# A change to a kernel

A Trainium2 kernel in raw Bass. Each change is traced through the code before it is run; then its result is given, and at the end why.

## The inputs

From the reference program:

~~~python
kernel_name = 'mk_adaln_ffn_d1_seqx_r4_4a0a41'
~~~

The reference program's inputs, by name, type and shape:

~~~text
x: float32 [2, 1024, 256]
cond_1024: float32 [2, 256]
L0_cond_Wx: float32 [256, 256]
L0_cond_Wh: float32 [256, 256]
L0_cond_b: float32 [256]
L0_ffn_gate_w: float32 [8, 256]
L0_ffn_wg: float32 [8, 1024, 256]
L0_ffn_wu: float32 [8, 1024, 256]
L0_ffn_wd: float32 [8, 256, 1024]
~~~

## The kernel

This version passes the check below. Parts that the changes do not touch are left out, as marked.

~~~python
from contextlib import ExitStack
import concourse.bass as bass
from concourse import mybir
F32 = mybir.dt.float32
F16 = mybir.dt.float16
I32 = mybir.dt.int32
ALU = mybir.AluOpType
ACT = mybir.ActivationFunctionType
AX = mybir.AxisListType
P = 128
# ... lines 11 to 23 stand in the diff
def build(nc, xT, x, h0T, wx, wh, bias, gateT, w_all, tok0, out):
    B, T, D = x.shape
    H = wh.shape[0]
    E = gateT.shape[2]
    KC = H // P
    TOK = B * T
    STEPS = P // B
    NBLK = T // STEPS
    PAIRS = NBLK // 2
    WIN = 2 * STEPS
    WCOL = w_all.shape[2]
    INNER = WCOL // (3 * KC)
# ... lines 36 to 41 stand in the diff
    RING = 4
    REGION = TOK + P
    ROW = 2 * H
    ROWP = H + PAD
    WINDOW = 2 * E
    FQ = 2 * (NBLK - FIRST)
    LEAST = FQ + 4
    QMAX = FQ + 2 * TOK // P + E - 1
    NQ = QMAX + 2 * WINDOW
# ... lines 51 to 57 stand in the diff
    with ExitStack() as ctx:
        def sb(name, shape, dt):
            return ctx.enter_context(nc.sbuf_tensor(name, shape, dt))
        def ps(name, shape, dt):
            return ctx.enter_context(nc.psum_tensor(name, shape, dt))
        def sem(name):
            return ctx.enter_context(nc.semaphore(name))
        w_hi = sb("w_hi", [P, E, WCOL], F16)
        w_lo = sb("w_lo", [P, E, WCOL], F16)
        w_hi_cols = w_hi[:].rearrange("p e c -> p (e c)")
        w_lo_cols = w_lo[:].rearrange("p e c -> p (e c)")
        ident32 = sb("ident32", [P, P], F32)
        ident16 = sb("ident16", [P, P], F16)
        tri = sb("tri", [P, P], F16)
        all1 = sb("all1", [P, P], F16)
        wx_sb = sb("wx_sb", [P, 2, H], F32)
        wh_hi = sb("wh_hi", [P, 2, H], F16)
        wh_lo = sb("wh_lo", [P, 2, H], F16)
        b_sb = sb("b_sb", [1, H], F32)
        ones = sb("ones", [1, STEPS], F32)
        h0 = sb("h0", [P, 2, B], F32)
        hi = sb("hi", [P, 2, 2, P], F16)
        lo = sb("lo", [P, 2, 2, P], F16)
        xt = sb("xt", [P, 2, 2, P], F32)
        gate_hi = sb("gate_hi", [P, 2, E], F16)
        gate_lo = sb("gate_lo", [P, 2, E], F16)
        rev = sb("rev", [P, E], F32)
        base = sb("base", [P, E], F32)
        seen = sb("seen", [P, 2, E], F16)
# ... lines 87 to 91 left out
        chosen = sb("chosen", [P, E], F16)
        rank = sb("rank", [P, E], F32)
        st = sb("st", [P, 8], F32)
# ... lines 95 to 97 left out
        rows16 = rows[:, :, 0:H].bitcast(F16)
        meta = rows[:, :, H:H + 2]
# ... lines 100 to 103 left out
        cut, at = {}, 0
        for name, n in dict(cmp=P, cnt=E, full=E, new=E, upto=E, step=E, had=E + 1, place=1, floor=1, qi=1, left=1,
                            ej=WINDOW, sj=WINDOW, gj=WINDOW, irow=WINDOW, qrow=NBLK, frow=NBLK, tri8=E * E).items():
            cut[name] = small[0:1, at:at + n]
            at += n
        cmp, cnt, full, new, upto, step_e, had, place, floor, qi, left, ej, sj, gj, irow, qrow, frow, tri8 = cut.values()
        qi, left = qi.bitcast(I32), left.bitcast(I32)
        tri8 = tri8.rearrange("p (a b) -> p a b", a=E)
        xrow = sb("xrow", [P, ROWP], F32)
        xrow16 = xrow[:, 0:H].bitcast(F16)
        xrow_meta = xrow[:, H:H + 2]
        x_T = sb("x_T", [P, 2 * KC, P], F16)
        meta_in = sb("meta_in", [P, 2], F32)
        place_now = sb("place_now", [P, 1], I32)
        weight_now = sb("weight_now", [P, 1], F32)
# ... lines 119 to 126 stand in the diff
        bank = [ps(f"bank{n}", [P, 512], F32) for n in range(8)]
        xw = bank[0:2]
        h32 = bank[2]
        p_y = bank[6]
        misc = bank[7]
        p_x = misc[:, 0:ROW // 2].bitcast(F16)
        p_rows = p_x
# ... lines 134 to 141 stand in the diff
        s_c = sem("consts_vector")
        s_cp = sem("consts_pool")
        s_padc = sem("pad_made")
# ... lines 145 to 158 left out
        s_ch = sem("chunk_hi")
        s_cl = sem("chunk_lo")
# ... lines 161 to 164 left out
        s_xtp = sem("tile_turned")
        s_xt = sem("tile_T")
        s_g = sem("gate_done")
# ... lines 168 to 174 stand in the diff
        s_mt = sem("meta_moved")
        s_y = sem("y_ready")
        s_scat = sem("y_added")
# ... lines 178 to 183 left out
        def is0(v):
            return isinstance(v, int) and v == 0
        def entry(eng, which, q):
            a = queue[0:1, which, q:q + 1] if isinstance(q, int) else queue[0:1, which, bass.ds(q, 1)]
# ... lines 188 to 196 stand in the diff
                        last=blk == NBLK - 1)
        def tiles_last(eng):
            eng.wait_ge(s_up, UP * (NBLK - UP_FROM + 1) + 1)
            return tiles_left(eng)
        @block.sync
        def _(sp):
            sp.dma_start(wh_sb, wh.rearrange("(k p) n -> p k n", p=P)).then_inc(s_w, 16)
            sp.dma_start(wx_sb[:], wx.rearrange("(k p) n -> p k n", p=P)).then_inc(s_w, 16)
            sp.dma_start(b_sb[:], bias).then_inc(s_w, 16)
            sp.dma_start(h0[:], h0T).then_inc(s_w, 16)
            sp.dma_start(gate_sb, gateT).then_inc(s_w, 16)
            sp.dma_start(tok[:], tok0).then_inc(s_w, 16)
            for i in range(2):
                sp.dma_start(xt[:, i], xT[:, :, i * P:(i + 1) * P]).then_inc(s_x[i], 16)
            def load_x(blk, i):
                sp.wait_ge(s_xw, blk + 1)
                sp.dma_start(xt[:, i], xT[:, :, bass.ds((blk + 2) * P, P)]).then_inc(s_x[i], 16)
            def load_tile(q):
                if not is0(q):
                    sp.wait_ge(s_xtp, q)
                    sp.wait_ge(s_mt, 3 * q - 2)
                row = entry(sp, 1, q)
                sp.dma_start(xrow[:], rows_dram[bass.ds(row, P), :]).then_inc(s_xrow, 16)
            def load_tile_a(blk):
                sp.wait_ge(s_up, UP * (blk - UP_FROM + 1))
                sp.wait_ge(s_sc, scattered)
                sp.reg_add(scattered, scattered, 32)
                load_tile(2 * (blk + 1 - FIRST))
            scattered = sp.alloc_register("scattered_count")
            sp.reg_mov(scattered, 32 * (FIRST - 1))
# ... lines 227 to 237 stand in the diff
            for n in range(WINDOW):
# ... lines 239 to 245 stand in the diff
                for i in range(2):
                    load_tile(2 * (pr * 2 + i - FIRST) + 1)
                    load_x(pr * 2 + i, i)
                    load_tile_a(pr * 2 + i)
            for i in range(2):
                load_tile(2 * (NBLK - 2 + i - FIRST) + 1)
                load_tile_a(NBLK - 2 + i)
            load_tile(FQ + 1)
            sp.wait_ge(s_up, UP * (NBLK - UP_FROM) + 2)
            for e in range(E):
                n = sp.value_load(counts_i[0:1, e:e + 1], min_val=0, max_val=TOK)
                sp.dma_start(rows_dram[bass.ds(n + e * REGION, P), :], pad[:]).then_inc(s_fill, 16)
            sp.wait_ge(s_fill, 16 * E)
            sp.wait_ge(s_sc, 32 * NBLK)
            sp.wait_ge(s_up, UP * (NBLK - UP_FROM + 1) + 1)
            m = tiles_left(sp)
            with sp.Fori(FQ + 2, m + LEAST) as q:
                load_tile(q)
            sp.wait_ge(s_scat_last, 16)
            sp.dma_start(out.rearrange("b t d -> (b t) d"), acc[0:TOK, :]).then_inc(s_out, 16)
            sp.wait_ge(s_out, 16)
        @block.tensor
        def _(pe):
            def xw_mm(i, p, q, start=False):
                m, k = q // 3, q % 3
                dst = xw[p][:, i * P:(i + 1) * P].rearrange("p (t c b) -> p t c b", c=2, b=B)[:, :, m, :]
                flags = dict(start=start, stop=False, skip_group_check=True)
                if k == 0:
                    return pe.matmul(dst, b_sb[0:1, m * P:(m + 1) * P], ones[0:1, :], **flags)
                mv = xt[:, i, k - 1, :].rearrange("p (t a b) -> p t a b", a=2, b=B)[:, :, p, :]
                return pe.matmul(dst, wx_sb[:, k - 1, m * P:(m + 1) * P], mv, **flags)
            def next_xw(blk, i, tt):
                for p in range(2):
                    if tt in XW_AT[p]:
                        q = XW_AT[p].index(tt)
                        if tt == min(XW_AT[0] + XW_AT[1]):
                            pe.wait_ge(s_x[1 - i], 16 * ((blk + 1) // 2 + 1) if isinstance(blk, int) else
                                       (blk - i) * 8 + 16 * (1 + i))
                        mm = xw_mm(1 - i, p, q)
                        if tt == max(XW_AT[0] + XW_AT[1]):
                            mm.then_inc(s_xw, 1)
            def route(i, gi, tt):
                if tt == 1:
                    n = 0
                    for k in range(2):
                        for hp, gp in ((hi, gate_hi), (hi, gate_lo), (lo, gate_hi)):
                            mm = pe.matmul(p_lg, hp[:, i, k, :], gp[:, k, :], start=(n == 0), stop=(n == 5))
                            n += 1
                    mm.then_inc(s_lg, 1)
                if tt in (4, 6):
                    pe.wait_ge(s_rt, gi * RT + 1)
                    src = hi if tt == 4 else lo
                    for k in range(2):
                        c = (0 if tt == 4 else H) + k * P
                        mm = pe.transpose(p_rows[:, c:c + P], src[:, i, k, :], ident16[:])
                    mm.then_inc(s_tr, 1)
                if tt == 14:
                    pe.wait_ge(s_rows, gi * 4 + 4)
                    pe.wait_ge(s_rt, gi * RT + 13)
                    pe.matmul(p_rank, tri[:], chosen[:], start=True, stop=False)
                    pe.matmul(p_rank, all1[:], seen[:, i, :], start=False, stop=True)
                    pe.matmul(p_cnt, all1[:], seen[:, 1 - i, :], start=False, stop=True,
                              skip_group_check=True).then_inc(s_rk, 1)
            def turn_x(q):
                pe.wait_ge(s_xrow, 16 * (q + 1))
# ... lines 311 to 361 stand in the diff
                pi, pt = (i, tt - 1) if tt else (1 - i, STEPS - 1)
                if tt in (2, 3):
                    pe.wait_ge(s_clr, 2 * blk + tt - 1)
                pe.wait_ge(s_hi, n + 1)
                for w in (wh_hi, wh_lo):
                    for m in range(2):
                        for k in range(2):
                            pe.matmul(preact(i, tt)[:, B * m:B * m + B], w[:, k, m * P:(m + 1) * P],
                                      hi[:, pi, k, B * pt:B * pt + B], start=False, stop=False, skip_group_check=True)
                pe.wait_ge(s_lo, n + 1)
                for m in range(2):
                    for k in range(2):
                        mm = pe.matmul(preact(i, tt)[:, B * m:B * m + B], wh_hi[:, k, m * P:(m + 1) * P],
                                       lo[:, pi, k, B * pt:B * pt + B], start=False, stop=False, skip_group_check=True)
                mm.then_inc(s_pre, 1)
                if not last:
# ... lines 378 to 388 stand in the diff
                if ahead and tt == TURN_X_AT[0]:
# ... lines 390 to 395 stand in the diff
                        step(pr * 2 + i, i, tt, **modes(pr, i))
            pe.wait_ge(s_prep, 6)
            pe.wait_ge(s_c, 3)
            pe.wait_ge(s_cp, 5)
            pe.wait_ge(s_x[0], 16)
            for p in range(2):
                for q in range(6):
                    mm = xw_mm(0, p, q, start=(q == 0))
            mm.then_inc(s_xw, 1)
            pair(0)
            pair(1)
# ... lines 407 to 453 stand in the diff
                    cols = slice((n % 2) * H, (n % 2 + 1) * H)
                    act.copy(rows16[:, n // 2, cols], p_rows[:, cols]).then_inc(s_rows, 1)
# ... lines 456 to 489 stand in the diff
                src = preact(i, tt).rearrange("p (c b) -> p c b", c=2)
                act.activation(hi[:, i, :, B * tt:B * tt + B], src, ACT.Tanh, scale=1 / SCALE).then_inc(s_hi, 1)
                act.activation(h32[:, 4 * (tt % 2):4 * (tt % 2) + 4], preact(i, tt), ACT.Tanh,
                               scale=1 / SCALE).then_inc(s_h32, 1)
# ... lines 494 to 509 stand in the diff
                        step(pr * 2 + i, i, tt, **modes(pr, i))
            act.wait_ge(s_w, 96)
            act.activation(st[:, 7:8], h0[:, 0, 0:1], ACT.Silu).then_inc(s_sil, 1)
            act.copy(hi[:, 1, :, P - B:P], h0[:]).then_inc(s_hi, 1)
            pair(0)
            pair(1)
# ... lines 516 to 548 stand in the diff
            def route(i, gi, tt):
                def done(k):
                    v.wait_ge(s_rt, gi * RT + k)
# ... lines 552 to 556 left out
                if tt == 3:
                    done(1)
                    op(v.tensor_reduce(st[:, 0:1], lg[:], AX.X, ALU.max))
                if tt == 4:
                    done(2)
                    op(v.scalar_tensor_tensor(out=pick[:], in0=lg[:], scalar=st[:, 0:1], in1=rev[:],
                                              op0=ALU.is_equal, op1=ALU.mult))
                if tt == 5:
                    done(3)
                    op(v.tensor_reduce(st[:, 4:5], pick[:], AX.X, ALU.max))
                if tt == 6:
                    done(4)
                    op(v.tensor_scalar(oh1[:], rev[:], st[:, 4:5], None, ALU.is_equal))
                if tt == 7:
                    done(5)
                    op(v.scalar_tensor_tensor(out=lg2[:], in0=oh1[:], scalar=NEG, in1=lg[:],
                                              op0=ALU.mult, op1=ALU.add))
                if tt == 8:
                    done(6)
                    op(v.tensor_reduce(st[:, 1:2], lg2[:], AX.X, ALU.max))
                if tt == 9:
                    done(7)
                    op(v.scalar_tensor_tensor(out=pick[:], in0=lg2[:], scalar=st[:, 1:2], in1=rev[:],
                                              op0=ALU.is_equal, op1=ALU.mult))
                if tt == 10:
                    done(8)
                    op(v.tensor_reduce(st[:, 4:5], pick[:], AX.X, ALU.max))
                    op(v.tensor_tensor(st[:, 5:6], st[:, 0:1], st[:, 1:2], ALU.subtract))
                if tt == 11:
                    done(10)
                    op(v.tensor_scalar(oh2[:], rev[:], st[:, 4:5], None, ALU.is_equal))
# ... lines 588 to 597 left out
                if tt == 16:
                    done(14)
                    op(v.tensor_tensor_reduce(pick[:], oh1[:], rank[:], 1.0, 0.0, ALU.mult, ALU.add, st[:, 2:3]))
                if tt == 17:
                    done(15)
                    op(v.tensor_tensor_reduce(pick[:], oh2[:], rank[:], 1.0, 0.0, ALU.mult, ALU.add, st[:, 3:4]))
# ... lines 604 to 606 left out
                    op(v.tensor_scalar(meta[:, 0, 1:2], st[:, 6:7], 0.5 / SCALE, 0.5 / SCALE, ALU.mult, ALU.add))
                if tt == 18:
                    op(v.tensor_scalar(meta[:, 1, 1:2], st[:, 6:7], -0.5 / SCALE, 0.5 / SCALE, ALU.mult, ALU.add))
                    op(v.tensor_copy(meta[:, :, 0:1], tok[:].unsqueeze(1).to_broadcast([P, 2, 1])))
                if tt == 19:
                    done(19)
                    op(v.tensor_scalar(tok[:], tok[:], float(STEPS), None, ALU.add))
                    v.wait_ge(s_rows, gi * 4 + 4)
                    op(v.tensor_copy(slot[:], st[:, 2:4]))
            def update(n, k, flush=False):
                if k == 15:
                    regs["at"] = v.value_load(qi, min_val=0, max_val=QMAX)
# ... lines 619 to 621 left out
                q3 = cmp[:, 0:E * NBLK].rearrange("p (e q) -> p e q", e=E)
# ... lines 623 to 627 left out
                elif k == 1:
                    o = v.tensor_tensor(q3, cnt.unsqueeze(2).to_broadcast([1, E, NBLK]),
                                        (frow if flush else qrow).unsqueeze(1).to_broadcast([1, E, NBLK]), ALU.is_ge)
                elif k == 2:
                    o = v.tensor_reduce(full, q3, AX.X, ALU.add)
                elif k == 3:
                    o = v.tensor_tensor(new, full, had[:, 0:E], ALU.subtract)
                elif k == 4:
                    o = v.tensor_tensor(e3, tri8, new.unsqueeze(1).to_broadcast([1, E, E]), ALU.mult)
                elif k == 5:
                    o = v.tensor_reduce(upto, e3, AX.X, ALU.add)
                elif k == 6:
                    o = v.tensor_tensor(j3, irow.unsqueeze(2).to_broadcast([1, WINDOW, E]), each(upto), ALU.is_ge)
                elif k == 7:
                    o = v.tensor_reduce(ej, j3, AX.X, ALU.add)
                elif k == 8:
                    o = v.tensor_tensor(step_e, had[:, 1:E + 1], had[:, 0:E], ALU.subtract)
                elif k == 9:
                    o = v.tensor_tensor(step_e, step_e, new, ALU.subtract)
                elif k == 10:
                    o = v.tensor_tensor(j3, j3, each(step_e), ALU.mult)
                elif k == 11:
                    o = v.tensor_reduce(sj, j3, AX.X, ALU.add)
                elif k == 12:
                    o = v.tensor_tensor(sj, sj, irow, ALU.add)
                elif k == 13:
                    o = v.tensor_scalar(sj, sj, had[:, 0:1], float(P), ALU.add, ALU.mult)
                elif k == 14:
                    o = v.scalar_tensor_tensor(out=gj, in0=ej, scalar=float(REGION), in1=sj,
                                               op0=ALU.mult, op1=ALU.add)
                elif k == 15:
                    o = v.tensor_scalar(queue[0:1, 0, bass.ds(regs["at"], WINDOW)], ej, float(E - 1), None, ALU.min)
                elif k == 16:
                    o = v.tensor_copy(queue[0:1, 1, bass.ds(regs["at"], WINDOW)], gj)
                elif k == 17:
                    o = v.tensor_copy(had[:, 0:E], full)
                elif k == 18:
                    o = v.tensor_scalar(floor, floor, 2.0, None, ALU.add)
                elif k == 19:
                    o = v.scalar_tensor_tensor(out=place, in0=upto[:, E - 1:E], scalar=place, in1=floor,
                                               op0=ALU.add, op1=ALU.max)
                elif k == 20:
                    o = v.tensor_copy(qi, place)
                else:
# ... lines 672 to 688 stand in the diff
                    v.wait_ge(s_mt, 3 * q)
                v.tensor_copy(meta_in[:], xrow_meta).then_inc(s_mt, 1)
            def shift(q):
                v.wait_ge(s_mt, 3 * q + 1)
                if not is0(q):
                    v.wait_ge(s_scat, 16 * q)
                v.tensor_copy(place_now[:], meta_in[:, 0:1]).then_inc(s_mt, 1)
# ... lines 696 to 710 stand in the diff
                v.wait_ge(s_h32, n + 1)
                v.tensor_tensor(lo[:, i, :, B * tt:B * tt + B],
                                h32[:, 4 * (tt % 2):4 * (tt % 2) + 4].rearrange("p (c b) -> p c b", c=2),
                                hi[:, i, :, B * tt:B * tt + B], ALU.subtract).then_inc(s_lo, 1)
                if tt < 2:
                    v.memset(xw[tt % 2][:, (1 - i) * P:(2 - i) * P], 0.0).then_inc(s_clr, 1)
                if routes:
                    route(1 - i, blk - 1, tt)
                    if not isinstance(blk, int) or blk >= UP_FROM:
                        if tt == 16:
                            update(blk - UP_FROM, 0)
# ... lines 722 to 742 stand in the diff
                        step(pr * 2 + i, i, tt, **modes(pr, i))
            v.memset(ones[:], 1.0).then_inc(s_c, 1)
            v.memset(all1[:], 1.0).then_inc(s_c, 1)
            v.memset(seen[:], 0.0).then_inc(s_c, 1)
            v.memset(rows[:, :, H:], 0.0)
            v.memset(had, 0.0)
# ... lines 749 to 754 stand in the diff
            v.tensor_scalar(wx_sb[:], wx_sb[:], SCALE, None, ALU.mult).then_inc(s_prep, 1)
            v.tensor_scalar(b_sb[:], b_sb[:], SCALE, None, ALU.mult).then_inc(s_prep, 1)
            v.wait_ge(s_prep, 4)
            v.scalar_tensor_tensor(out=wh_lo[:], in0=wh_sb, scalar=SCALE, in1=wh_hi[:],
                                   op0=ALU.mult, op1=ALU.subtract).then_inc(s_prep, 1)
            v.scalar_tensor_tensor(out=gate_lo[:], in0=gate_sb, scalar=SCALE, in1=gate_hi[:],
                                   op0=ALU.mult, op1=ALU.subtract).then_inc(s_prep, 1)
            v.wait_ge(s_hi, 1)
            v.tensor_tensor(lo[:, 1, :, P - B:P], h0[:], hi[:, 1, :, P - B:P], ALU.subtract).then_inc(s_lo, 1)
            v.wait_ge(s_cp, 5)
            v.wait_ge(s_padc, 3)
            v.wait_ge(s_hid, 1)
            pair(0)
            pair(1)
# ... lines 769 to 808 stand in the diff
                return pool.iota(out, pattern, base=base_, channel_multiplier=mult,
                                 allow_small_or_imprecise_dtypes=True)
            pool.memset(ident32[:], 0.0).then_inc(s_cp, 1)
# ... lines 812 to 815 left out
            pool.affine_select(out=ident32[:], in_=ident32[:], compare_op=ALU.not_equal, fill=1.0, base=0,
# ... lines 817 to 822 left out
            pool.tensor_copy(ident16[:], ident32[:]).then_inc(s_cp, 1)
# ... lines 824 to 827 left out
            iota(qrow, [[P, NBLK]], P)
            iota(frow, [[P, NBLK]], 1)
            iota(pad[:, H:H + 1], [[0, 1]], TOK, 1).then_inc(s_padc, 1)
# ... lines 831 to 834 left out
            def scatter_rows():
                pool.wait_ge(s_cp, 5)
                pool.wait_ge(s_rt, routed)
                for k in range(2):
                    pool.indirect_dma_start(rows_dram, bass.IndirectOffsetOnAxis(ap=slot[:, k:k + 1], axis=0),
                                            rows[:, k, :], None).then_inc(s_sc, 16)
                pool.reg_add(routed, routed, RT)
            def add_results(s=s_scat):
                pool.wait_ge(s_acc, 16 * (2 + WINDOW))
                pool.wait_ge(s_y, ready)
                pool.indirect_dma_start(acc, bass.IndirectOffsetOnAxis(ap=place_now[:, 0:1], axis=0),
                                        y_sb[:], None, compute_op=ALU.add).then_inc(s, 16)
                pool.reg_add(ready, ready, 1)
            for _ in range(FIRST - 1):
                scatter_rows()
            with pool.Fori(FIRST, NBLK):
# ... lines 851 to 856 left out
            m = tiles_last(pool)
            with pool.Fori(FQ + 2, m + LEAST - 1):
# ... lines 859 to 892 left out
~~~

## The check

Each version is built for the chip and then run in the instruction-level simulator with its race detector on. The run must end, and the outputs must be finite and agree with the reference within bounds. A version can fail by a data race, a semaphore race, a deadlock, NaN or inf, wrong values, a read of memory that it has not written, or a refusal by the build. The simulator fills memory that was never written with NaN and refuses most reads of bytes that still belong to an earlier tile. The race detector takes semaphore waits and drains, with what follows from them, as order. Queue order serves between TensorE's matmuls and transposes, except in the row-tile case below; on another engine it does not order a compute instruction's write after an earlier compute instruction's read, whatever the distance. It also counts as data races, when nothing orders them, two engines on one PSUM bank and 32-partition quadrant, reads included; two matmuls from different row tiles of one tiling mode into one bank and quadrant; and two Pool instructions in which different Q7 cores both read or both write the same 16 partitions, the cores being counted from each operand's start partition. A wait on an engine's compute instruction covers its earlier compute instructions. Most reads of SBUF or PSUM bytes last written under another tensor's name are refused, padding included.

## Change 1, to the kernel above

~~~diff
--- before.py
+++ after.py
@@ -11,13 +11,16 @@
 SCALE = 16.0
 NEG = -3.0e38
 PAD = 8
-G_AT, U_AT = (8, 14), (11, 17)
-SILU_AT, MUL_AT = (11, 17), (14, 20)
-TURN_AT, HI_AT, LO_AT = (20, 23), (21, 24), (22, 25)
-DOWN_AT, Y_AT = 26, 32
-TILE_B = 24
-TURN_X_AT, X_OUT_AT = (57, 21), (58, 22)
-TAKE_AT, SHIFT_AT = (58, 24), (63, 48)
+ROWS_AT = (8, 9, 10, 11)
+TILE_AT = (2, 34)
+G_AT, U_AT = (0, 8), (4, 12)
+SILU_AT, MUL_AT = (4, 5, 12, 13), (8, 9, 16, 17)
+HI_AT, LO_AT = (10, 11, 18, 19), (11, 12, 19, 20)
+DOWN_AT = (16, 17, 18, 19, 22, 23, 24, 25)
+SHIFT_AT, Y_AT = 22, 27
+TURN_X_AT, X_OUT_AT = (61, 29), (62, 30)
+TAKE_AT = (61, 29)
+BURST_AT = range(22, 28)
 XW_AT = ((3, 5, 7, 25, 45, 49), (4, 22, 24, 46, 48, 56))
 UPDATE_AT = (26, 27, 28, 29, 30, 31, 32, 33, 34, 35, 36, 37, 39, 40, 41, 42, 43, 45, 47, 50, 51, 52)
 FIRST = 4
@@ -36,6 +39,7 @@
     HALF = INNER // 2
     IC = INNER // P
     HC = IC // 2
+    QC = IC // 4 * P
     GU = KC * 2 * INNER
     CHUNK = 512
     NCH = E * WCOL // CHUNK
@@ -51,7 +55,7 @@
     RT = 21
     UP = len(UPDATE_AT)
     UP_FROM = 2
-    assert KC == 2 and B == 2 and HALF == 512 and NCH <= STEPS + 36 and FIRST % 2 == 0
+    assert KC == 2 and B == 2 and HALF == 512 and 2 * NCH <= 3 * STEPS and FIRST % 2 == 0
     rows_dram = nc.dram_tensor("expert_rows", (E * REGION + WINDOW * P, ROWP), F32, kind="Internal").ap()
     acc = nc.dram_tensor("accumulated", (TOK + P, H), F32, kind="Internal").ap()
     w_cols = w_all.rearrange("p e c -> p (e c)")
@@ -119,8 +123,8 @@
         y_sb = sb("y_sb", [P, H], F32)
         arena = sb("arena", [P, 2 * INNER], F32)
         hid = arena[:, 0:INNER]
-        hT_hi = arena[:, INNER:INNER + INNER // 2].bitcast(F16).rearrange("p (c t) -> p c t", c=IC)
-        hT_lo = arena[:, INNER + INNER // 2:2 * INNER].bitcast(F16).rearrange("p (c t) -> p c t", c=IC)
+        hT_hi = arena[:, INNER:INNER + INNER // 2].bitcast(F16)
+        hT_lo = arena[:, INNER + INNER // 2:2 * INNER].bitcast(F16)
         stage = arena[:].rearrange("p (a c) -> p a c", a=RING)
         wh_sb = stage[:, 0, :].rearrange("p (k n) -> p k n", k=2)
         gate_sb = stage[:, 1, 0:2 * E].rearrange("p (k e) -> p k e", k=2)
@@ -134,8 +138,9 @@
         p_lg = misc[:, 0:E]
         p_rank = misc[:, 256:256 + E]
         p_cnt = misc[:, 320:320 + E]
-        BETWEEN = dict(g=(bank[3], bank[3]), u=(bank[4], bank[4]), h=(bank[5], bank[5]))
-        AFTER = dict(g=(bank[3], bank[0]), u=(bank[4], bank[1]), h=(bank[5], bank[2]))
+        BETWEEN = dict(g=(bank[3], bank[3]), u=(bank[4], bank[4]))
+        AFTER = dict(g=(bank[3], bank[0]), u=(bank[4], bank[1]))
+        spare = bank[5]
         s_w = sem("weights_in")
         s_x = [sem("x_in0"), sem("x_in1")]
         s_st = [sem(f"stage_in{n}") for n in range(RING)]
@@ -168,7 +173,6 @@
         s_u = sem("up_done")
         s_sil = sem("silu_done")
         s_hid = sem("hidden_done")
-        s_th = sem("hidden_turned")
         s_hhi = sem("hT_hi_done")
         s_hlo = sem("hT_lo_done")
         s_d = sem("down_done")
@@ -188,9 +192,11 @@
             return eng.value_load(a, min_val=0, max_val=(E - 1, E * REGION + (WINDOW - 1) * P)[which])
         def tiles_left(eng):
             return eng.value_load(left, min_val=0, max_val=QMAX - LEAST)
-        def chunk_of(t):
-            n = t if t < STEPS else (t - 28 if t >= STEPS + 28 else None)
-            return n if n is not None and n < NCH else None
+        def split_of(blk, tt):
+            n = blk * STEPS + tt - 4 if isinstance(blk, int) else -1
+            return n if 0 <= n < 2 * NCH else None
+        def half_stage(n):
+            return stage[:, n // 2 % RING, (n % 2) * CHUNK // 2:(n % 2 + 1) * CHUNK // 2]
         def modes(pr, i):
             blk = pr * 2 + i if isinstance(pr, int) else None
             return dict(routes=blk != 0, tiles=blk is None or blk >= FIRST, ahead=blk is None or blk >= FIRST - 1,
@@ -227,11 +233,10 @@
             sp.wait_ge(s_prep, 6)
             for c in range(NCH):
                 if c >= RING:
-                    sp.wait_ge(s_cl, c - RING + 1)
+                    sp.wait_ge(s_cl, 2 * (c - RING + 1))
                 sp.dma_start(stage[:, c % RING], w_cols[:, c * CHUNK:(c + 1) * CHUNK]).then_inc(s_st[c % RING], 16)
-                if c == STEPS:
-                    load_x(0, 0)
-            load_x(1, 1)
+                if c in (16, 48, 80):
+                    load_x((c - 16) // 32, (c - 16) // 32 % 2)
             sp.dma_start(acc[0:TOK, :], x.rearrange("b t d -> (b t) d")).then_inc(s_acc, 16)
             sp.wait_ge(s_padc, 3)
             sp.dma_start(acc[TOK:TOK + P, :], pad[:, 0:H]).then_inc(s_acc, 16)
@@ -239,7 +244,6 @@
                 a = E * REGION + n * P
                 sp.dma_start(rows_dram[a:a + P, :], pad[:]).then_inc(s_acc, 16)
             sp.wait_ge(s_acc, 16 * (2 + WINDOW))
-            load_x(2, 0)
             load_x(3, 1)
             load_tile_a(3)
             with sp.Fori(FIRST // 2, PAIRS - 1) as pr:
@@ -311,51 +315,51 @@
                 for c in range(2 * KC):
                     mm = pe.transpose(p_x[:, c * P:(c + 1) * P], xrow16[:, c * P:(c + 1) * P], ident16[:])
                 mm.then_inc(s_xtp, 1)
-            def gate_up(e, up, h, banks, n0, n1):
-                prods = [(xpart, w, k) for k in range(KC) for xpart, w in ((k, w_hi), (KC + k, w_hi), (k, w_lo))]
-                dst = banks["u" if up else "g"][h]
-                for n in range(n0, n1):
-                    xpart, w, k = prods[n]
-                    a = k * 2 * INNER + up * INNER + h * HALF
-                    rhs = w[:, bass.ds(e, 1), a:a + HALF].rearrange("p a c -> p (a c)")
-                    mm = pe.matmul(dst[:], x_T[:, xpart, :], rhs, start=(n == 0), stop=(n == 3 * KC - 1),
-                                   skip_group_check=True)
-                if n1 == 3 * KC:
+            def gate_up(e, up, c, banks):
+                h, a = c // HC, up * INNER + c * P
+                dst = banks["u" if up else "g"][h][:, (c % HC) * P:(c % HC + 1) * P]
+                n = 0
+                for k in range(KC):
+                    for w, xpart in ((w_hi, k), (w_hi, KC + k), (w_lo, k)):
+                        lhs = w[:, bass.ds(e, 1), k * 2 * INNER + a:k * 2 * INNER + a + P]
+                        mm = pe.matmul(dst, lhs.rearrange("p a c -> p (a c)"), x_T[:, xpart, :],
+                                       start=(n == 0), stop=(n == 3 * KC - 1), skip_group_check=True)
+                        n += 1
+                if c % HC == HC - 1:
                     mm.then_inc(s_u if up else s_g, 1)
-            def turn_hidden(q, h, banks):
-                pe.wait_ge(s_hid, 2 * q + h + 2)
-                if h and banks is BETWEEN:
-                    pe.wait_ge(s_hlo, 2 * q + 1)
-                for c in range(HC):
-                    a = h * HALF + c * P
-                    mm = pe.transpose(banks["h"][h][:, c * P:(c + 1) * P], hid[:, a:a + P], ident32[:])
-                mm.then_inc(s_th, 1)
-            def down(e, q, n0, n1):
-                if n0 == 0:
-                    pe.wait_ge(s_hlo, 2 * q + 2)
-                parts = ((hT_hi, w_hi), (hT_hi, w_lo), (hT_lo, w_hi))
-                for n in range(n0, n1):
-                    c, (hp, w) = n // 3, parts[n % 3]
+            def down(e, q, c):
+                if c % HC == 0:
+                    pe.wait_ge(s_hlo, 4 * q + 6 + 2 * (c // HC))
+                for n, (hp, w) in enumerate(((hT_hi, w_hi), (hT_hi, w_lo), (hT_lo, w_hi))):
                     rhs = w[:, bass.ds(e, 1), GU + c * H:GU + (c + 1) * H].rearrange("p a c -> p (a c)")
-                    mm = pe.matmul(p_y[:, 0:H], hp[:, c, :], rhs, start=(n == 0), stop=(n == 3 * IC - 1))
-                if n1 == 3 * IC:
+                    mm = pe.matmul(p_y[:, 0:H], hp[:, c * P:(c + 1) * P], rhs, start=(c == 0 and n == 0),
+                                   stop=(c == IC - 1 and n == 2))
+                if c == IC - 1:
                     mm.then_inc(s_d, 1)
+            def keep_warm(n):
+                while n > 0:
+                    pe.matmul(spare[:, 0:min(n, 4) * P], wh_hi[:, 0, 0:P], w_hi_cols[:, 0:min(n, 4) * P],
+                              start=True, stop=True, skip_group_check=True)
+                    n -= 4
             experts = {}
             def tile(blk, a, tt):
                 q = 2 * (blk - FIRST) + a
-                for h in range(2):
-                    for up, at in ((0, G_AT[h]), (1, U_AT[h])):
-                        if at <= tt < at + 3:
-                            if tt == at:
-                                if h == 0 and not up:
-                                    pe.wait_ge(s_xt, q + 1)
-                                    experts[a] = entry(pe, 0, q)
-                                pe.wait_ge(s_hid if up else s_sil, 2 * q + h + 1)
-                            gate_up(experts[a], up, h, BETWEEN, 2 * (tt - at), 2 * (tt - at) + 2)
-                    if tt == TURN_AT[h]:
-                        turn_hidden(q, h, BETWEEN)
-                if DOWN_AT <= tt < DOWN_AT + 6:
-                    down(experts[a], q, 4 * (tt - DOWN_AT), 4 * (tt - DOWN_AT) + 4)
+                busy = False
+                for up in range(2):
+                    at = (G_AT, U_AT)[up]
+                    for h in range(2):
+                        if tt == at[h]:
+                            if h == 0 and not up:
+                                pe.wait_ge(s_xt, 2 * q + 2)
+                                experts[a] = entry(pe, 0, q)
+                            pe.wait_ge(s_hid if up else s_sil, 4 * q + 2 * h + 1)
+                        if at[h] <= tt < at[h] + HC:
+                            gate_up(experts[a], up, HC * h + tt - at[h], BETWEEN)
+                            busy = True
+                if tt in DOWN_AT:
+                    down(experts[a], q, DOWN_AT.index(tt))
+                    busy = True
+                return busy
             def step(blk, i, tt, routes, tiles, ahead, last):
                 t = i * STEPS + tt
                 n = blk * STEPS + tt
@@ -378,11 +382,15 @@
                     next_xw(blk, i, tt)
                 if routes:
                     if tt == 1 and tiles:
-                        pe.wait_ge(s_xt, 2 * (blk - FIRST) + 1)
+                        pe.wait_ge(s_xt, 4 * (blk - FIRST) + 2)
                     route(1 - i, blk - 1, tt)
                 if tiles:
-                    tile(blk, 0, tt)
-                    tile(blk, 1, tt - TILE_B)
+                    a = tile(blk, 0, tt - TILE_AT[0])
+                    b = tile(blk, 1, tt - TILE_AT[1])
+                    if tt in BURST_AT:
+                        keep_warm(5 if a or b else 9)
+                    elif not (a or b) and tt != 1:
+                        keep_warm(6)
                     if tt == TURN_X_AT[1]:
                         pe.wait_ge(s_up, UP * (blk - UP_FROM) + 1)
                         turn_x(2 * (blk - FIRST) + 1)
@@ -390,6 +398,8 @@
                     if not tiles:
                         pe.wait_ge(s_up, UP * (blk - UP_FROM) + 1)
                     turn_x(2 * (blk + 1 - FIRST))
+                if ahead and not tiles and tt >= STEPS - 8:
+                    keep_warm(9)
             def pair(pr):
                 for i in range(2):
                     for tt in range(STEPS):
@@ -407,47 +417,47 @@
             with pe.Fori(FIRST // 2, PAIRS - 1) as pr:
                 pair(pr)
             pair(PAIRS - 1)
-            def all_gate_up(q):
+            def all_gate_up(q, halves=(0, 1)):
+                if 0 in halves:
+                    experts[0] = entry(pe, 0, q)
+                    pe.wait_ge(s_xt, 2 * q + 2)
+                    pe.wait_ge(s_hid, 4 * q + 1)
+                for h in halves:
+                    for up in range(2):
+                        for c in range(HC):
+                            gate_up(experts[0], up, h * HC + c, AFTER)
+            def all_down(q, turn=None):
                 e = entry(pe, 0, q)
-                pe.wait_ge(s_xt, q + 1)
-                pe.wait_ge(s_hid, 2 * q + 1)
-                for h in range(2):
-                    for up in range(2):
-                        gate_up(e, up, h, AFTER, 0, 3 * KC)
-            def all_down(q):
-                down(entry(pe, 0, q), q, 0, 3 * IC)
-            def all_turn(q):
-                for h in range(2):
-                    turn_hidden(q, h, AFTER)
+                for c in range(IC):
+                    if c == HC and turn is not None:
+                        turn_x(turn)
+                    down(e, q, c)
             pe.wait_ge(s_hi, T + 1)
             pe.wait_ge(s_lo, T + 1)
-            pe.wait_ge(s_xt, FQ + 1)
-            for tt in (1, 4, 6):
-                route(1, NBLK - 1, tt)
-            all_gate_up(FQ)
+            pe.wait_ge(s_xt, 2 * FQ + 2)
+            route(1, NBLK - 1, 1)
+            all_gate_up(FQ, (0,))
+            route(1, NBLK - 1, 4)
+            route(1, NBLK - 1, 6)
+            all_gate_up(FQ, (1,))
             route(1, NBLK - 1, 14)
-            all_turn(FQ)
             pe.wait_ge(s_up, UP * (NBLK - UP_FROM) + 1)
             turn_x(FQ + 1)
             all_down(FQ)
             all_gate_up(FQ + 1)
             m = tiles_last(pe)
             turn_x(FQ + 2)
-            all_turn(FQ + 1)
             with pe.Fori(FQ + 2, m + LEAST - 1) as q:
                 all_gate_up(q)
-                turn_x(q + 1)
-                all_down(q - 1)
-                all_turn(q)
+                all_down(q - 1, q + 1)
             all_gate_up(m + LEAST - 1)
             all_down(m + LEAST - 2)
-            all_turn(m + LEAST - 1)
             all_down(m + LEAST - 1)
         @block.scalar
         def _(act):
             def route(gi, tt):
-                if 7 <= tt < 11:
-                    n = tt - 7
+                if tt in ROWS_AT:
+                    n = ROWS_AT.index(tt)
                     act.wait_ge(s_tr, gi * 2 + 2)
                     if n == 0 and not is0(gi):
                         act.wait_ge(s_sc, gi * 32)
@@ -456,34 +466,36 @@
                 if tt == 12:
                     act.wait_ge(s_rt, gi * RT + 10)
                     act.activation(st[:, 6:7], st[:, 5:6], ACT.Tanh, scale=0.5 / SCALE).then_inc(s_tanh, 1)
-            def x_out(q):
-                act.wait_ge(s_xtp, q + 1)
-                act.copy(x_T[:].rearrange("p c t -> p (c t)"), p_x[:, 0:ROW]).then_inc(s_xt, 1)
-            def silu(q, h, banks):
-                act.wait_ge(s_g, 2 * q + 1 + h)
-                act.activation(hid[:, h * HALF:(h + 1) * HALF], banks["g"][h][:], ACT.Silu,
-                               scale=1 / SCALE).then_inc(s_sil, 1)
-            def hidden_hi(q, h, banks):
-                act.wait_ge(s_th, 2 * q + 1 + h)
-                act.copy(hT_hi[:, h * HC:(h + 1) * HC, :].rearrange("p c t -> p (c t)"),
-                         banks["h"][h][:]).then_inc(s_hhi, 1)
+            def x_out(q, parts=(0, 1)):
+                for n in parts:
+                    act.wait_ge(s_xtp, q + 1)
+                    act.copy(x_T[:, KC * n:KC * (n + 1), :].rearrange("p c t -> p (c t)"),
+                             p_x[:, KC * n * P:KC * (n + 1) * P]).then_inc(s_xt, 1)
+            def silu(q, j, banks):
+                if j % 2 == 0:
+                    act.wait_ge(s_g, 2 * q + 1 + j // 2)
+                act.wait_ge(s_hlo, 4 * q + j + 1)
+                act.activation(hid[:, j * QC:(j + 1) * QC], banks["g"][j // 2][:, (j % 2) * QC:(j % 2 + 1) * QC],
+                               ACT.Silu, scale=1 / SCALE).then_inc(s_sil, 1)
+            def hidden_hi(q, j):
+                act.wait_ge(s_hid, 4 * q + j + 2)
+                act.copy(hT_hi[:, j * QC:(j + 1) * QC], hid[:, j * QC:(j + 1) * QC]).then_inc(s_hhi, 1)
             def weigh(q):
                 act.wait_ge(s_d, q + 1)
                 act.wait_ge(s_mt, 3 * q + 3)
                 act.activation(y_sb[:], p_y[:, 0:H], ACT.Copy, scale=weight_now[:, 0:1]).then_inc(s_y, 1)
             def tile(blk, a, tt):
                 q = 2 * (blk - FIRST) + a
-                for h in range(2):
-                    if tt == SILU_AT[h]:
-                        silu(q, h, BETWEEN)
-                    if tt == HI_AT[h]:
-                        hidden_hi(q, h, BETWEEN)
+                if tt in SILU_AT:
+                    silu(q, SILU_AT.index(tt), BETWEEN)
+                if tt in HI_AT:
+                    hidden_hi(q, HI_AT.index(tt))
                 if tt == Y_AT:
                     weigh(q)
-            def split(c):
+            def split(n):
+                c, cols = n // 2, slice(n * CHUNK // 2, (n + 1) * CHUNK // 2)
                 act.wait_ge(s_st[c % RING], 16 * (c // RING + 1))
-                act.activation(w_hi_cols[:, c * CHUNK:(c + 1) * CHUNK], stage[:, c % RING], ACT.Copy,
-                               scale=SCALE).then_inc(s_ch, 1)
+                act.activation(w_hi_cols[:, cols], half_stage(n), ACT.Copy, scale=SCALE).then_inc(s_ch, 1)
             def step(blk, i, tt, routes, tiles, ahead, last):
                 n = blk * STEPS + tt
                 act.wait_ge(s_pre, n + 1)
@@ -494,16 +506,14 @@
                 if routes:
                     route(blk - 1, tt)
                 if tiles:
-                    tile(blk, 0, tt)
-                    tile(blk, 1, tt - TILE_B)
-                    if tt == X_OUT_AT[1]:
-                        x_out(2 * (blk - FIRST) + 1)
-                if ahead and tt == X_OUT_AT[0]:
-                    x_out(2 * (blk + 1 - FIRST))
-                if isinstance(blk, int) and blk < 2:
-                    c = chunk_of(n)
-                    if c is not None:
-                        split(c)
+                    tile(blk, 0, tt - TILE_AT[0])
+                    tile(blk, 1, tt - TILE_AT[1])
+                    if 0 <= tt - X_OUT_AT[1] < 2:
+                        x_out(2 * (blk - FIRST) + 1, (tt - X_OUT_AT[1],))
+                if ahead and 0 <= tt - X_OUT_AT[0] < 2:
+                    x_out(2 * (blk + 1 - FIRST), (tt - X_OUT_AT[0],))
+                if split_of(blk, tt) is not None:
+                    split(split_of(blk, tt))
             def pair(pr):
                 for i in range(2):
                     for tt in range(STEPS):
@@ -516,33 +526,31 @@
             with act.Fori(FIRST // 2, PAIRS - 1) as pr:
                 pair(pr)
             pair(PAIRS - 1)
-            for tt in range(7, 11):
+            def all_silu(q):
+                for j in range(4):
+                    silu(q, j, AFTER)
+            def all_hi(q):
+                for j in range(4):
+                    hidden_hi(q, j)
+            for tt in ROWS_AT:
                 route(NBLK - 1, tt)
             route(NBLK - 1, 12)
-            for h in range(2):
-                silu(FQ, h, AFTER)
-            for h in range(2):
-                hidden_hi(FQ, h, AFTER)
+            all_silu(FQ)
+            all_hi(FQ)
             x_out(FQ + 1)
             weigh(FQ)
-            for h in range(2):
-                silu(FQ + 1, h, AFTER)
+            all_silu(FQ + 1)
             m = tiles_last(act)
             x_out(FQ + 2)
-            for h in range(2):
-                hidden_hi(FQ + 1, h, AFTER)
+            all_hi(FQ + 1)
             with act.Fori(FQ + 2, m + LEAST - 1) as q:
-                silu(q, 0, AFTER)
-                silu(q, 1, AFTER)
+                all_silu(q)
                 x_out(q + 1)
                 weigh(q - 1)
-                hidden_hi(q, 0, AFTER)
-                hidden_hi(q, 1, AFTER)
-            silu(m + LEAST - 1, 0, AFTER)
-            silu(m + LEAST - 1, 1, AFTER)
+                all_hi(q)
+            all_silu(m + LEAST - 1)
             weigh(m + LEAST - 2)
-            hidden_hi(m + LEAST - 1, 0, AFTER)
-            hidden_hi(m + LEAST - 1, 1, AFTER)
+            all_hi(m + LEAST - 1)
             weigh(m + LEAST - 1)
         @block.vector
         def _(v):
@@ -672,17 +680,16 @@
                     o = v.tensor_scalar(left, place, -float(LEAST), 0.0, ALU.add, ALU.max)
                 o.then_inc(s_up, 1)
             regs = {}
-            def times_up(q, h, banks):
-                v.wait_ge(s_sil, 2 * q + 2 + h)
-                v.wait_ge(s_u, 2 * q + 1 + h)
-                part = hid[:, h * HALF:(h + 1) * HALF]
-                v.scalar_tensor_tensor(out=part, in0=banks["u"][h][:], scalar=1 / SCALE, in1=part,
-                                       op0=ALU.mult, op1=ALU.mult).then_inc(s_hid, 1)
-            def hidden_lo(q, h, banks):
-                v.wait_ge(s_hhi, 2 * q + 1 + h)
-                cs = slice(h * HC, (h + 1) * HC)
-                v.tensor_tensor(hT_lo[:, cs, :].rearrange("p c t -> p (c t)"), banks["h"][h][:],
-                                hT_hi[:, cs, :].rearrange("p c t -> p (c t)"), ALU.subtract).then_inc(s_hlo, 1)
+            def times_up(q, j, banks):
+                v.wait_ge(s_sil, 4 * q + 2 + j)
+                v.wait_ge(s_u, 2 * q + 1 + j // 2)
+                part = hid[:, j * QC:(j + 1) * QC]
+                v.scalar_tensor_tensor(out=part, in0=banks["u"][j // 2][:, (j % 2) * QC:(j % 2 + 1) * QC],
+                                       scalar=1 / SCALE, in1=part, op0=ALU.mult, op1=ALU.mult).then_inc(s_hid, 1)
+            def hidden_lo(q, j):
+                v.wait_ge(s_hhi, 4 * q + j + 1)
+                cols = slice(j * QC, (j + 1) * QC)
+                v.tensor_tensor(hT_lo[:, cols], hid[:, cols], hT_hi[:, cols], ALU.subtract).then_inc(s_hlo, 1)
             def take(q):
                 v.wait_ge(s_xrow, 16 * (q + 1))
                 if not is0(q):
@@ -696,15 +703,16 @@
                 v.tensor_copy(weight_now[:], meta_in[:, 1:2]).then_inc(s_mt, 1)
             def tile(blk, a, tt):
                 q = 2 * (blk - FIRST) + a
-                for h in range(2):
-                    if tt == MUL_AT[h]:
-                        times_up(q, h, BETWEEN)
-                    if tt == LO_AT[h]:
-                        hidden_lo(q, h, BETWEEN)
-            def split(c):
-                v.wait_ge(s_ch, c + 1)
-                cols = slice(c * CHUNK, (c + 1) * CHUNK)
-                v.scalar_tensor_tensor(out=w_lo_cols[:, cols], in0=stage[:, c % RING], scalar=SCALE,
+                if tt in MUL_AT:
+                    times_up(q, MUL_AT.index(tt), BETWEEN)
+                if tt in LO_AT:
+                    hidden_lo(q, LO_AT.index(tt))
+                if tt == SHIFT_AT:
+                    shift(q)
+            def split(n):
+                v.wait_ge(s_ch, n + 1)
+                cols = slice(n * CHUNK // 2, (n + 1) * CHUNK // 2)
+                v.scalar_tensor_tensor(out=w_lo_cols[:, cols], in0=half_stage(n), scalar=SCALE,
                                        in1=w_hi_cols[:, cols], op0=ALU.mult, op1=ALU.subtract).then_inc(s_cl, 1)
             def step(blk, i, tt, routes, tiles, ahead, last):
                 n = blk * STEPS + tt
@@ -722,21 +730,14 @@
                         if tt in UPDATE_AT[1:]:
                             update(blk - UP_FROM, UPDATE_AT.index(tt))
                 if tiles:
-                    tile(blk, 0, tt)
-                    tile(blk, 1, tt - TILE_B)
+                    tile(blk, 0, tt - TILE_AT[0])
+                    tile(blk, 1, tt - TILE_AT[1])
                     if tt == TAKE_AT[1]:
                         take(2 * (blk - FIRST) + 1)
-                    if tt == SHIFT_AT[1]:
-                        shift(2 * (blk - FIRST) + 1)
-                if ahead:
-                    if tt == TAKE_AT[0]:
-                        take(2 * (blk + 1 - FIRST))
-                    if tt == SHIFT_AT[0]:
-                        shift(2 * (blk + 1 - FIRST))
-                if isinstance(blk, int) and blk < 2:
-                    c = chunk_of(n)
-                    if c is not None:
-                        split(c)
+                if ahead and tt == TAKE_AT[0]:
+                    take(2 * (blk + 1 - FIRST))
+                if split_of(blk, tt) is not None:
+                    split(split_of(blk, tt))
             def pair(pr):
                 for i in range(2):
                     for tt in range(STEPS):
@@ -749,6 +750,8 @@
             v.memset(place, 0.0)
             v.memset(qi.bitcast(F32), 0.0)
             v.memset(floor, -2.0).then_inc(s_hid, 1)
+            v.wait_ge(s_hid, 1)
+            v.memset(st[:, 7:8], 0.0).then_inc(s_hlo, 4)
             v.wait_ge(s_w, 96)
             v.tensor_scalar(wh_hi[:], wh_sb, SCALE, None, ALU.mult).then_inc(s_prep, 1)
             v.tensor_scalar(gate_hi[:], gate_sb, SCALE, None, ALU.mult).then_inc(s_prep, 1)
@@ -769,40 +772,39 @@
             with v.Fori(FIRST // 2, PAIRS - 1) as pr:
                 pair(pr)
             pair(PAIRS - 1)
+            def all_times_up(q):
+                for j in range(4):
+                    times_up(q, j, AFTER)
+            def all_lo(q):
+                for j in range(4):
+                    hidden_lo(q, j)
             for tt in range(2, 14):
                 route(1, NBLK - 1, tt)
-            for h in range(2):
-                times_up(FQ, h, AFTER)
+            all_times_up(FQ)
             for tt in range(15, 20):
                 route(1, NBLK - 1, tt)
             last = NBLK - UP_FROM
             update(last, 0)
             v.wait_ge(s_up, UP * last + 1)
             v.tensor_copy(counts_i[:], cnt).then_inc(s_up, 1)
+            all_lo(FQ)
+            shift(FQ)
             take(FQ + 1)
-            for h in range(2):
-                hidden_lo(FQ, h, AFTER)
             for k in range(1, UP):
                 update(last, k, flush=True)
+            all_times_up(FQ + 1)
+            m = tiles_last(v)
+            all_lo(FQ + 1)
             shift(FQ + 1)
-            for h in range(2):
-                times_up(FQ + 1, h, AFTER)
-            m = tiles_last(v)
             take(FQ + 2)
-            for h in range(2):
-                hidden_lo(FQ + 1, h, AFTER)
             with v.Fori(FQ + 2, m + LEAST - 1) as q:
-                times_up(q, 0, AFTER)
-                times_up(q, 1, AFTER)
+                all_times_up(q)
+                all_lo(q)
                 shift(q)
                 take(q + 1)
-                hidden_lo(q, 0, AFTER)
-                hidden_lo(q, 1, AFTER)
-            times_up(m + LEAST - 1, 0, AFTER)
-            times_up(m + LEAST - 1, 1, AFTER)
+            all_times_up(m + LEAST - 1)
+            all_lo(m + LEAST - 1)
             shift(m + LEAST - 1)
-            hidden_lo(m + LEAST - 1, 0, AFTER)
-            hidden_lo(m + LEAST - 1, 1, AFTER)
         @block.gpsimd
         def _(pool):
             def iota(out, pattern, base_, mult=0):
~~~

### Trace

1. The diff, in order.
- Constants: a new schedule. Tiles a=0 and a=1 start at tt 2 and 34. SILU, MUL, HI and LO have four entries each, DOWN eight. BURST_AT is new, TURN_AT is gone.
- `QC` is a quarter of INNER; the NCH assertion changes.
- `hT_hi`/`hT_lo` become flat views of `arena`.
- BETWEEN and AFTER lose "h"; bank 5 becomes `spare`; `s_th` goes.
- `split_of` and `half_stage` split weights in halves over four blocks; `s_ch` and `s_cl` count halves.
- SP: `load_x` moves into the chunk loop.
- PE: `gate_up` has weights stationary, so hidden comes out transposed; `down` goes per chunk; `keep_warm` is new; `all_down` holds `turn_x`.
- ACT: `silu` and `hidden_hi` go in quarters, `x_out` in two parts.
- DVE: `times_up` and `hidden_lo` go in quarters, `shift` moves into `tile`, and a start-up `v.memset(st[:, 7:8], 0.0).then_inc(s_hlo, 4)` appears. The tails are reordered.

2. Gate and up into banks 3 and 4. INNER is 1024 (HALF = 512), so IC=8, HC=4, QC=256. Each c writes 128 columns of one bank with start on its first product. The start clears has_written for the whole bank, as the Trainium skill's PSUM page states. Earlier groups in that bank are finished by then, so only bits they no longer need are lost. Does half 1 overwrite bank 3 under a reader? PE waits `s_sil` at 4q+3; the start-up Silu gives 1, each tile 4, so 4q+3 means quarters 0 and 1 of q are read. For u, `s_hid` starts at 1 (the floor memset) and 4q+3 likewise means two `times_up`. Half 0 waits 4q+1, all of the previous tile. Closed by `pe.wait_ge(s_hid if up else s_sil, 4 * q + 2 * h + 1)`.

3. The hidden buffers. `silu(q, j)` writes hid quarter j after `s_hlo >= 4q+j+1`. With a seed of 4, `hidden_lo(q-1, j)` is increment 4+4(q-1)+j+1 = 4q+j+1, so the counts agree. For q=0, j=0..3 the thresholds are 1..4, all met by the seed. `hidden_hi` waits `s_hid` 4q+j+2, which is `times_up(q, j)`. `hidden_lo` waits `s_hhi` 4q+j+1. `down` waits 4q+6 for chunks 0..3 (two quarters) and 4q+8 for the rest. All consistent.

4. Does `hidden_hi(q)` overwrite hT while `down(q-1)` still reads? Between steps, tile 0 runs down at tt 18..27 and tile 1 starts at 34; tile 1 ends down at 59. The chain `s_u` to `times_up` to `s_hid` covers PE's earlier matmuls. In the tail PE issues `all_gate_up(q)` before `all_down(q-1)`, but ACT puts `weigh(q-1)`, which waits `s_d` at q, before `all_hi(q)`. Closed by that wait.

5. The seed instruction. DVE runs `v.memset(floor, -2.0).then_inc(s_hid, 1)`, `v.wait_ge(s_hid, 1)`, then `v.memset(st[:, 7:8], 0.0)`, and only afterwards `v.wait_ge(s_w, 96)`. Who else touches st column 7? ACT opens with `act.wait_ge(s_w, 96)` and `act.activation(st[:, 7:8], h0[:, 0, 0:1], ACT.Silu).then_inc(s_sil, 1)`. Both write the same 4 bytes in all 128 partitions.

6. Is there an edge between those two writes? `s_w` gets 6×16 = 96 from SP's first six DMAs (wh, wx, b, h0, gate, tok), which SP issues with no wait before them. So `s_w` says nothing of DVE, and ACT's first instruction depends only on those DMAs. In the other direction DVE's memset depends only on `s_hid`, which the floor memset on DVE itself raises. ACT waits `s_hlo` only at its first `silu`, long after its write; DVE consults `s_sil` only in `times_up`, and waits `s_hi` only after the memset. All ACT definitions above its first wait issue nothing. Nothing orders the writes in either direction, whichever lands first. The value in the column has no later printed use, but the accesses still overlap.

7. Weight splitting. With E=8, NCH = 8×6144/512 = 96 and there are 192 halves at steps 4..195. Chunk c waits `s_cl` 2(c-3), both halves of chunk c-4. `load_x(0,0)` at c=16 follows s_cl 26; `load_x(1,1)` at c=48 follows s_cl 90, about step 93, before blk 2 tt 3 = step 131 needs it before... PE in blk 1 needs x of blk 2 at step 67, which c=16 supplied; blk 2 needs x of blk 3 at step 131, supplied by c=48; blk 3 needs that of blk 4 at step 195, supplied at about step 157. No cycle.

8. `keep_warm` writes only `spare` (bank 5), which no other engine uses now. It reads `wh_hi` and the first 512 columns of `w_hi`, split by ACT in blk 0. It first runs in blk 3 at tt 56, after PE waits on later ACT increments. N is at most 512, one bank. Legal and ordered.

9. x_T. `x_out(q)` gives two `s_xt` increments, so 2q+2 is both parts. The next tile's turn is at tt 61 (or 29), after the last gate/up of the current tile at 34+15 = 49 (or 17). Misc-bank reuse by the route at tt 1 is guarded by `s_xt >= 4(blk-FIRST)+2`, which is q=2(blk-FIRST) complete. Closed.

10. Tail order. `shift(FQ)` precedes `take(FQ+1)`, which waits `s_mt` at 3(FQ+1). In the loop `turn_x(q+1)` needs the row load behind `take(q)`, done in the previous trip. `weigh(q-1)` needs `s_mt` 3q, from `shift(q-1)`, also earlier. `all_lo(q)` needs `all_hi(q)`, behind `weigh(q-1)`, behind `all_down(q-1)`, whose lo quarters were finished a trip earlier. No deadlock found.

11. Weighing. The hidden-transposed path and its counters hold, as do the split rings and the tail. The one fault is steps 5 and 6: the DVE memset and the ACT Silu write `st[:, 7:8]` with no order between them, at start-up and on every schedule. A race detector that takes only waits and drains as order is expected to report this first, as a write-write data race in SBUF.

Verdict before the run: it fails with a data race (chance of passing: 6 in 100).

### Result

The version failed with a data race.

~~~text
RaceCondition: Single-core race (core 0)
WRITE(st) without proper synchronization with prior op WRITE(st) which is DVE instruction #9, but this WRITE is only synchronized with DVE instructions through #0.
Prior Instruction I-17200 : DVE Memset out=[dt.float32@st_set+7:[[8, 128], [1, 1]]] mode=Const constant=0  update:S[hT_lo_done]+=4
Current Instruction I-14400 : ACT Activation wait:S[weights_in]>=96 out=[dt.float32@st_set+7:[[8, 128], [1, 1]]] in=[dt.float32@h0_set:[[4, 128], [1, 1]], 0, 1, 0] func=ActivationFunctionType.Silu  update:S[silu_done]++1
~~~

## Trying a fix

Steps 5 and 6 found it: DVE instruction #9 (I-17200, the `s_hlo` seed) and ACT's warm-up Silu (I-14400) both write `st` column 7, and ACT knows DVE only through #0. The seed needs bytes whose next writer already waits on later DVE work: column 6.

~~~diff
--- before.py
+++ after.py
@@ -752,5 +752,5 @@
             v.memset(floor, -2.0).then_inc(s_hid, 1)
             v.wait_ge(s_hid, 1)
-            v.memset(st[:, 7:8], 0.0).then_inc(s_hlo, 4)
+            v.memset(st[:, 6:7], 0.0).then_inc(s_hlo, 4)
             v.wait_ge(s_w, 96)
             v.tensor_scalar(wh_hi[:], wh_sb, SCALE, None, ALU.mult).then_inc(s_prep, 1)
~~~

Column 6 is first written by ACT's Tanh behind `act.wait_ge(s_rt, gi * RT + 10)`; those increments come from DVE after the seed, so the two writes are ordered. Column 7 keeps only the Silu. The seed of 4 and every count stay as they were. No wait is added, so no new deadlock. The remaining risk is a second fault in the new schedule that the start-up race hid, or a use of column 6 in left-out lines. Chance of passing: 86 in 100.

The patched version passed the check.

The pass confirms that column 6 is a sound place for the seed: the value 4 and the thresholds stay, and no second fault showed. The patch cures the race without an added wait. Two phrases were loose: after the patch the seed itself comes before "first written by ACT's Tanh", and "keeps only the Silu" holds for printed lines. The left-out uses were named as a risk. That the `s_rt` increments come from DVE rests on the left-out body of `op` in DVE's `route`; the pass fits it. The chip remains untested.

## Why change 1 failed

The deciding rule is the check's: two engines' writes of the same bytes need order that follows from waits or drains. Before the change the Silu line was the only printed writer of column 7, so its missing wait on DVE did no harm.

On a chip the engines do run unsynchronized, as the Trainium skill's architecture page says. Yet no printed line reads column 7, and the seed does not depend on its value, so the outputs would likely be unharmed (not run; some vector lines are left out).

The trace in hindsight. Steps 5 and 6 decided it, and both hold. Recounted: thresholds 1 to 4 met by the seed, `down` at 4q+6 and 4q+8, `s_cl` 26 and 90, halves at steps 4 to 195, last gate/up at 49 or 17. Step 7 rested on an E of 8. The patched version differs only in the column that the seed clears, so its pass bears out the conclusions of steps 2 to 4 and 7 to 10 in the simulator: no second fault, no deadlock. It settles nothing about the chip.

To carry over. When a start-up instruction is added only to seed a semaphore, check who else writes its dummy output and whether a wait joins the two engines; a scratch cell that another engine's start-up instruction uses as its output already has a writer.
